# A change to a kernel

A Trainium2 kernel in raw Bass. Each change is traced through the code before it is run; then its result is given, and at the end why.

## The kernel

This version passes the check below. Parts that the changes do not touch are left out, as marked.

~~~python
from contextlib import ExitStack
import concourse.bass as bass
from concourse import mybir
ALU = mybir.AluOpType
ACT = mybir.ActivationFunctionType
AX = mybir.AxisListType
F32 = mybir.dt.float32
BF16 = mybir.dt.bfloat16
EPS = 1e-5
P = 128
def build(nc, x, ln_gamma, ln_beta, in_proj_w, conv_w, conv_b, x_proj_w, dt_proj_w, dt_proj_b, A_log, D,
          out_proj_w, centroids, ln_g, ln_b, w1, b1, w2, b2, out):
    B, L, DM = x.shape
    DI, NS = A_log.shape
    R = dt_proj_w.shape[1]
    K = conv_w.shape[1]
    E, F, _ = w1.shape
    TB = L // P
    NC = DI // P
    NF = F // P
    BC = 2 * NS
    PADL = K - 1
    EXPERTS = 8
    AHEAD = 3
    GROUPS = (tuple(range(B - 1)), (B - 1,))
    NG = len(GROUPS)
    NT = [len(g) * TB + E - 1 for g in GROUPS]
    ROUNDS = [len(g) * TB for g in GROUPS]
    FIRST = [sum(NT[:g]) for g in range(NG + 1)]
    assert DM == P and L == 512 and NS == 16
    rows, n_rows = {}, 0
    for name, count in (("gamma", 1), ("beta", 1), ("conv_b", NC), ("dt_b", NC), ("D", NC), ("ln_g", E),
                        ("ln_b", E), ("cent", E)):
        rows[name] = n_rows
        n_rows += count
    ctx = ExitStack()
    with ctx:
        def sb(name, shape, dt=F32):
            return ctx.enter_context(nc.sbuf_tensor(name, shape, dt))
        def ps(name, shape, dt=F32):
            return ctx.enter_context(nc.psum_tensor(name, shape, dt))
        def sem(name):
            return ctx.enter_context(nc.semaphore(name))
        vec_rows = sb("vec_rows", [n_rows, P])
        win_raw = sb("win_raw", [P, 2 * NC, DM])
        xp_raw = sb("xp_raw", [R + BC, DI])
        dtw_raw = sb("dtw_raw", [P, NC, R])
        wo_raw = sb("wo_raw", [P, DI])
        w1_raw = sb("w1_raw", [P, E * NF, DM])
        w2_raw = sb("w2_raw", [P, E, F])
        convw = sb("convw", [P, NC, K])
        alog = sb("alog", [P, NC, NS])
        b2_sb = sb("b2_sb", [E, DM])
        ident = sb("ident", [P, P])
        pick32 = sb("pick32", [3 * BC, BC])
        pick = sb("pick", [3 * BC, BC], BF16)
        vec = sb("vec", [P, n_rows])
        Aneg = sb("Aneg", [P, NC, NS])
        winT = sb("winT", [P, NC, K, P])
        wzT = sb("wzT", [P, DI])
        xpT = sb("xpT", [P, NC, 3 * BC + R])
        dtwT = sb("dtwT", [P, NC, P])
        woT = sb("woT", [P, NC, DM])
        w1T = w1_raw[:, :, :].rearrange("p (e j) d -> p e (j d)", e=E)
        w2T = w2_raw[:, :, :].rearrange("p e (j d) -> p e j d", j=NF)
        lnb_diag = sb("lnb_diag", [P, E, E])
        b1_split = sb("b1_split", [E, 3, F], BF16)
        b1_rows = sb("b1_rows", [3, E, F], BF16)
        ones16 = sb("ones16", [P, P], BF16)
        before32 = sb("before32", [P, P])
        before = sb("before", [P, P], BF16)
# ... lines 72 to 141 left out
        hh = sb("hh", [P, NF, P])
        b1_sb = hh[0:E, :, :].rearrange("p j s -> p (j s)")
        b1_rest = hn[0:E, :]
        yg = xe
# ... lines 146 to 149 left out
        psF = [ps(f"psF{i}", [P, 512]) for i in range(2)]
        psU = ps("psU", [P, 512])
        psD = ps("psD", [P, 512])
        x_tiles = [nc.dram_tensor(f"x_tiles{g}", [NT[g] * P, DM], F32).ap() for g in range(NG)]
        y_tiles = [nc.dram_tensor(f"y_tiles{g}", [NT[g] * P, DM], F32).ap() for g in range(NG)]
        b1_turn = nc.dram_tensor("b1_turn", [E, 3, F], BF16).ap()
        CHUNKS = [[(lo, min(lo + 4, NT[g])) for lo in range(0, NT[g], 4)] for g in range(NG)]
        S = {}
        for name in """vec_in win_in convw_in xp_in dtw_in wo_in alog_in b2_in w1_in w2_in
                ident_ok pick_ok pads_ok firstw_ok vecT_mm vec_ok tap_ok win_mm win_ok small_mm small_ok
                aexp_ok aneg_ok w1_mm w1_ok w2_mm w2_ok diag_ok b1_mm b1_split_ok b1_turn_in b1_rows_in w1g_ok b1_in
                ones_ok before_ok consts_ok zero_ok tiles_zero rank_ok
                hot16_ok rank_mm slot_ok te_ok xsT_mm xsT_ok up_mm relu_ok hh_mm hh_ok down_mm ys_ok gate_ok
# ... lines 163 to 174 left out
        xs_in = [[sem(f"xs_in{g}_{i}") for i in range(len(CHUNKS[g]))] for g in range(NG)]
        def col(name, i=0):
            return vec[:, rows[name] + i:rows[name] + i + 1]
        FRONT = (("front_moments", 0), ("front_root", 1), ("front_norm", 2), ("front_turn", 3), ("front_conv0", 4),
                 ("front_conv1", 5), ("front_z", 6), ("front_silu", 6), ("front_xproj", 8), ("front_parts", 8),
                 ("front_dt", 9), ("front_abs", 9), ("front_exp", 10), ("front_rounding", 11), ("front_log", 11),
                 ("front_sub", 11), ("front_add", 12), ("front_uD", 12), ("front_dtu", 13), ("front_res", 15))
        TAIL = (("tail_turn", 0), ("tail_proj", 1), ("tail_moments", 1), ("tail_root", 2), ("tail_norm", 2),
                ("tail_xeT", 3), ("tail_base", 3), ("tail_aff", 4), ("tail_choose", 4), ("tail_gate", 5),
                ("tail_rank", 5), ("tail_hot", 6), ("tail_bias", 7))
        LAST = 140
        agenda = [[] for _ in range(LAST + 1)]
        for b in range(1, B):
            for name, at in FRONT:
                agenda[NS * (b - 1) + at].append((name, b))
        routed = []
        for b in range(B):
            begin = NS * (b + 1) + (11 if b < B - 2 else 3 if b < B - 1 else 1)
            for name, at in TAIL:
                agenda[begin + at].append((name, b))
                if name == "tail_rank":
                    for g in range(NG):
                        if b == GROUPS[g][-1]:
                            agenda[begin + at].append(("route", g))
                            agenda[begin + at].append(("scatter", g))
                            agenda[begin + at + 1].append(("load_tiles", g))
                            routed.append(begin + at)
        for e in range(E):
            agenda[EXPERTS + e].append(("turn_expert", e))
        agenda[EXPERTS + E].append(("b1_shift", 0))
        agenda[EXPERTS + E + 1].append(("split_b1", 0))
        at = 0
        done = []
        for g in range(NG):
            at = max(at, routed[g] + 3)
            for m in range(FIRST[g], FIRST[g + 1] + 1):
                agenda[at].append(("tile", (m if m < FIRST[g + 1] else None, m - 1 if m > FIRST[g] else None)))
                at += 1
            done.append(at)
        for g, done in enumerate(done):
            agenda[done].append(("store_tiles", g))
            for i, b in enumerate(GROUPS[g]):
                agenda[done + 2 + i].append(("gather", b))
                agenda[done + 3 + i].append(("finish", b))
                agenda[done + 3 + i].append(("store", b))
        def steps(n, have):
            for name, i in agenda[n]:
                if name in have:
                    have[name](i)
        block = ctx.enter_context(nc.Block())
        @block.sync
        def _(sp_):
            def load_x(b):
                if b >= 2:
                    sp_.wait_ge(S["xh_ok"], b - 1)
                    sp_.wait_ge(S["xres_ok"], b - 1)
                sp_.dma_start(xt[b % 2][:, :, :], x[b].rearrange("(j p) d -> p j d", p=P)).then_inc(x_in[b], 16)
            load_x(0)
            one = [("gamma", ln_gamma), ("beta", ln_beta), ("conv_b", conv_b), ("dt_b", dt_proj_b), ("D", D)]
            for name, v in one:
                n = v.shape[0] // P
                sp_.dma_start(vec_rows[rows[name]:rows[name] + n, :], v.rearrange("(a n) -> a n", n=P))\
                   .then_inc(S["vec_in"], 16)
            for name, v in (("ln_g", ln_g), ("ln_b", ln_b), ("cent", centroids)):
                sp_.dma_start(vec_rows[rows[name]:rows[name] + E, :], v).then_inc(S["vec_in"], 16)
            sp_.dma_start(b1_sb[:, :], b1).then_inc(S["b1_in"], 16)
            load_x(1)
            for e in range(E):
                sp_.dma_start(w1_raw[:, e * NF:(e + 1) * NF, :], w1[e].rearrange("(j p) d -> p j d", p=P))\
                   .then_inc(S["w1_in"], 16)
                sp_.dma_start(w2_raw[:, e, :], w2[e]).then_inc(S["w2_in"], 16)
            sp_.wait_ge(S["zero_ok"], 1)
            for g in range(NG):
                for lo, hi in CHUNKS[g]:
                    sp_.dma_start(x_tiles[g][lo * P:hi * P, :].rearrange("(i p) d -> p i d", p=P), xe[0][:, 0:hi - lo, :])\
                       .then_inc(S["tiles_zero"], 16)
            load_x(2)
            sp_.wait_ge(S["b1_split_ok"], 3)
            sp_.dma_start(b1_turn, b1_split[:, :, :]).then_inc(S["b1_turn_in"], 16)
            sp_.wait_ge(S["b1_turn_in"], 16)
            sp_.dma_start(b1_rows[:, :, :], b1_turn.rearrange("e i f -> i e f")).then_inc(S["b1_rows_in"], 16)
            load_x(3)
            def load_tiles(g):
                sp_.wait_ge(scattered[g], 16 * TB * len(GROUPS[g]))
                if g:
                    sp_.wait_ge(S["xsT_mm"], FIRST[g])
                for (lo, hi), xs_ok in zip(CHUNKS[g], xs_in[g]):
                    sp_.dma_start(xs[:, lo:hi, :], x_tiles[g][lo * P:hi * P, :].rearrange("(i p) d -> p i d", p=P))\
                       .then_inc(xs_ok, 16)
            def store_tiles(g):
                for lo, hi in CHUNKS[g]:
                    sp_.wait_ge(S["ys_ok"], FIRST[g] + hi)
                    sp_.dma_start(y_tiles[g][lo * P:hi * P, :].rearrange("(i p) d -> p i d", p=P), ys[:, lo:hi, :])\
                       .then_inc(y_stored[g], 16)
            have = dict(load_tiles=load_tiles, store_tiles=store_tiles)
            for n in range(LAST + 1):
                steps(n, have)
        @block.tensor
        def _(pe):
            def turn_weights_0():
                pe.wait_ge(S["ident_ok"], 2)
                pe.wait_ge(S["vec_in"], 16 * 8)
                pe.transpose(psF[0][:, 0:n_rows], vec_rows[:, :], ident[0:n_rows, 0:n_rows])\
                  .then_inc(S["vecT_mm"], 1)
                for c in range(NC):
                    pe.wait_ge(S["tap_ok"], K * (c + 1))
                    bank = (psU, psD)[c]
                    for k in range(K):
                        t = pe.transpose(bank[:, k * P:(k + 1) * P], win_tap[:, c, k, :], ident[:, :])
                    t.then_inc(S["win_mm"], 1)
                for c in range(NC):
                    t = pe.transpose(psF[1][:, c * P:(c + 1) * P], win_raw[:, NC + c, :], ident[:, :])
                t.then_inc(S["win_mm"], 1)
                pe.wait_ge(S["xp_in"], 16)
                pe.wait_ge(S["dtw_in"], 16)
                pe.wait_ge(S["wo_in"], 16)
                pe.wait_ge(S["vec_ok"], 1)
                pe.wait_ge(S["win_ok"], 1)
                for c in range(NC):
                    pe.transpose(psF[0][:, c * 64:c * 64 + R + BC], xp_raw[:, c * P:(c + 1) * P],
                                 ident[0:R + BC, 0:R + BC])
                    pe.transpose(psU[0:R, c * P:(c + 1) * P], dtw_raw[:, c, :], ident[:, :])
                for c in range(NC):
                    t = pe.transpose(psF[0][:, 128 + c * P:128 + (c + 1) * P], wo_raw[:, c * P:(c + 1) * P],
                                     ident[:, :])
                t.then_inc(S["small_mm"], 1)
            def turn_expert(e):
                pe.wait_ge(S["w1_in"], 16 * E)
                pe.wait_ge(S["w2_in"], 16 * E)
                if e == 0:
                    pe.wait_ge(S["u_ok"], 2 * 2)
                else:
                    pe.wait_ge(S["w1_ok"], e)
                for j in range(NF):
                    t = pe.transpose(psU[:, j * P:(j + 1) * P], w1_raw[:, e * NF + j, :], ident[:, :])
                t.then_inc(S["w1_mm"], 1)
                if e:
                    pe.wait_ge(S["w2_ok"], e)
                for j in range(NF):
                    t = pe.transpose(psD[:, j * P:(j + 1) * P], w2_raw[:, e, j * P:(j + 1) * P], ident[:, :])
                t.then_inc(S["w2_mm"], 1)
            def b1_shift(_):
                pe.wait_ge(S["w1_ok"], E)
                pe.wait_ge(S["diag_ok"], 1)
                pe.wait_ge(S["b1_in"], 16)
                for e in range(E):
                    pe.matmul(psU[0:E, :], lnb_diag[:, e, :], w1T[:, e, :], start=(e == 0), stop=False)
                pe.matmul(psU[0:E, :], ident[0:E, 0:E], b1_sb[:, :], start=False, stop=True).then_inc(S["b1_mm"], 1)
            def front_turn(b):
                if b == 0:
                    pe.wait_ge(S["small_ok"], 4)
                elif b != 2:
                    pe.wait_ge(S["u_ok"], 2 * b)
                else:
                    pe.wait_ge(S["b1_split_ok"], 3)
                pe.wait_ge(S["xh_ok"], b + 1)
                for j in range(TB):
                    t = pe.transpose(psU[:, j * P:(j + 1) * P], xh[:, j, :], ident[:, :])
                t.then_inc(S["hT_mm"], 1)
            def front_conv(b, c):
                pe.wait_ge(S["hT_ok"], b + 1)
                if c == 0:
                    if b == 0:
                        pe.wait_ge(S["win_ok"], 2)
                        pe.wait_ge(S["pads_ok"], 1)
                    elif b != 2:
                        pe.wait_ge(S["u_ok"], 2 * b)
                    else:
                        pe.wait_ge(S["w2_ok"], E)
                bank = (psD, psU)[c]
                for k in range(K):
                    t = pe.matmul(bank[:, :], winT[:, c, k, :], hT[:, k:k + L], start=(k == 0), stop=(k == K - 1))
                t.then_inc(S["conv_mm"], 1)
            def front_z(b):
                for i in range(2):
# ... lines 350 to 355 left out
                    for j in range(2):
                        t = pe.matmul(psF[i][:, j * DI:(j + 1) * DI],
                                      hT[:, PADL + (2 * i + j) * P:PADL + (2 * i + j + 1) * P], wzT[:, :],
                                      start=True, stop=True)
                    t.then_inc(S["z_mm"], 1)
            def front_xproj(b):
                pe.wait_ge(S["u_ok"], 2 * b + 2)
                pe.wait_ge(S["zs_ok"], 2 * b + 1)
                for c in range(NC):
                    t = pe.matmul(psF[0][0:3 * BC + R, :], xpT[:, c, :], u[:, c, :], start=(c == 0), stop=(c == NC - 1))
                t.then_inc(S["xp_mm"], 1)
            def front_dt(b):
                pe.wait_ge(S["dtlow_ok"], b + 1)
                pe.wait_ge(S["parts_ok"], b + 1)
                pe.wait_ge(S["zs_ok"], 2 * b + 2)
                for c in range(NC):
                    pe.matmul(psF[c][:, :], dtwT[3 * BC:3 * BC + R, c, :], dtlow[3 * BC:3 * BC + R, :],
                              start=True, stop=True).then_inc(S["dt_mm"], 1)
            def spread_B(n):
                b, s = divmod(n, NS)
                pe.wait_ge(S["parts_ok"], b + 1)
                if n:
                    pe.wait_ge(S["dBu_ok"], n)
                pe.matmul(psB[:, :], pick[:, s:s + 1].broadcast_to([3 * BC, P]), parts[b % 2][:, :], start=True, stop=True)\
                  .then_inc(S["Bb_mm"], 1)
            def spread_C(n):
                b, s = divmod(n, NS)
                if n:
                    pe.wait_ge(S["Cb_ok"], n)
                pe.matmul(psC[:, :], pick[:, NS + s:NS + s + 1].broadcast_to([3 * BC, P]), parts[b % 2][:, :], start=True, stop=True)\
                  .then_inc(S["Cb_mm"], 1)
            def add_up(src, first):
                for j in range(TB):
                    for c in range(NC):
                        t = pe.matmul(psY[:, j, c * P:(c + 1) * P], src[:, c, j * P:(j + 1) * P], ident[:, :],
                                      start=first and j % 2 == 0 and c == 0, stop=True, is_transpose=True,
                                      skip_group_check=True)
                return t
            def sum_state(n):
                b, s = divmod(n, NS)
                if s == 0:
                    if b:
                        pe.wait_ge(S["yz_ok"], b)
                    pe.wait_ge(S["uD_ok"], 2 * b + 2)
                    add_up(uD, True)
                pe.wait_ge(S["hC_ok"], n + 1)
                add_up(hC[n % AHEAD], False).then_inc(S["sum_mm"], 1)
            def tail_turn(b):
                pe.wait_ge(S["yz_ok"], b + 1)
                pe.wait_ge(S["rv_ok"], 2 * min(b + 3, B))
                if b:
                    pe.wait_ge(S["b2_ok"], b)
                for c in range(NC):
                    for j in range(TB):
                        t = pe.transpose(psF[c][:, j * P:(j + 1) * P], yz[:, j, c * P:(c + 1) * P], ident[:, :])
                    t.then_inc(S["yzT_mm"], 1)
            def tail_proj(b):
                pe.wait_ge(S["yzT_ok"], 2 * b + 2)
                for j in range(TB):
                    for c in range(NC):
                        t = pe.matmul(psF[0][:, j * DM:(j + 1) * DM], yzT[:, c, j * P:(j + 1) * P], woT[:, c, :],
                                      start=(c == 0), stop=(c == NC - 1))
                t.then_inc(S["op_mm"], 1)
            def tail_xeT(b):
                pe.wait_ge(S["xe_ok"], b + 1)
                for j in range(TB):
                    t = pe.transpose(psF[1][:, j * P:(j + 1) * P], xe[b][:, j, :], ident[:, :])
                t.then_inc(S["xeT_mm"], 1)
            def tail_aff(b):
                pe.wait_ge(S["xeT_ok"], b + 1)
                pe.wait_ge(S["x1_ok"], b + 1)
                for j in range(TB):
                    t = pe.matmul(psF[0][:, j * E:(j + 1) * E], xeT[:, j * P:(j + 1) * P],
                                  vec[:, rows["cent"]:rows["cent"] + E], start=True, stop=True)
                t.then_inc(S["aff_mm"], 1)
# ... lines 431 to 442 left out
            def tail_hot(b):
                pe.wait_ge(S["hot_ok"], b + 1)
                for j in range(TB):
                    t = pe.transpose(psF[1][0:E, j * P:(j + 1) * P], hot[b][:, j, :], ident[:, :])
                t.then_inc(S["hotT_mm"], 1)
            def tail_bias(b):
                pe.wait_ge(S["hotT_ok"], b + 1)
                pe.wait_ge(S["b2_in"], 16)
                pe.wait_ge(S["rank_ok"], b + 1)
                for j in range(TB):
                    t = pe.matmul(psF[0][:, j * DM:(j + 1) * DM], hotT[:, j * P:(j + 1) * P], b2_sb[:, :],
                                  start=True, stop=True)
                t.then_inc(S["b2_mm"], 1)
            expert = {}
            def take(m):
# ... lines 458 to 461 left out
                if m == 0:
                    pe.wait_ge(S["u_ok"], 2 * B)
                    pe.wait_ge(S["b1_rows_in"], 16)
                    pe.wait_ge(S["w1g_ok"], E)
                    pe.wait_ge(S["ones_ok"], 1)
                for (lo, hi), xs_ok in zip(CHUNKS[g], xs_in[g]):
                    if i == lo:
                        pe.wait_ge(xs_ok, 16)
                if m:
                    pe.wait_ge(S["relu_ok"], m)
                pe.transpose(psU[:, 0:P], xs[:, i, :], ident[:, :]).then_inc(S["xsT_mm"], 1)
                expert[m] = pe.value_load(te[g][0:1, i:i + 1], min_val=0, max_val=E - 1)
            def tile(pair):
                m, d = pair
                if m is not None:
                    take(m)
                if d is not None:
                    pe.wait_ge(S["relu_ok"], d + 1)
                    if d:
                        pe.wait_ge(S["ys_ok"], d)
                    for j in range(NF):
                        t = pe.transpose(psD[:, j * P:(j + 1) * P], hn[:, j * P:(j + 1) * P], ident[:, :])
                    t.then_inc(S["hh_mm"], 1)
                if m is not None:
                    pe.wait_ge(S["xsT_ok"], m + 1)
                    pe.matmul(psU[:, :], ones16[0:3, :], b1_rows[:, bass.ds(expert[m], 1), :],
                              start=True, stop=False)
                    pe.matmul(psU[:, :], xsT[:, :], w1T[:, bass.ds(expert[m], 1), :], start=False, stop=True)\
                      .then_inc(S["up_mm"], 1)
                if d is not None:
                    pe.wait_ge(S["hh_ok"], d + 1)
                    for j in range(NF):
                        t = pe.matmul(psD[:, 0:DM], hh[:, j, :], w2T[:, bass.ds(expert[d], 1), j, :],
                                      start=(j == 0), stop=(j == NF - 1))
                    t.then_inc(S["down_mm"], 1)
            have = dict(tail_turn=tail_turn, tail_proj=tail_proj, tail_xeT=tail_xeT, tail_aff=tail_aff,
                        tail_rank=tail_rank, tail_hot=tail_hot, tail_bias=tail_bias, tile=tile, turn_expert=turn_expert,
                        b1_shift=b1_shift, front_turn=front_turn,
                        front_conv0=lambda b: front_conv(b, 0), front_conv1=lambda b: front_conv(b, 1), front_z=front_z, front_xproj=front_xproj, front_dt=front_dt)
            turn_weights_0()
            front_turn(0)
            front_conv(0, 0)
            front_conv(0, 1)
            front_z(0)
            front_xproj(0)
            front_dt(0)
            spread_B(0)
            spread_C(0)
            for n in range(LAST + 1):
                if n + 1 < B * NS:
                    spread_B(n + 1)
                    spread_C(n + 1)
                if 1 <= n <= B * NS and n % NS != 1:
                    sum_state(n - 1)
                steps(n, have)
                if n < B * NS and n % NS == 1:
                    sum_state(n - 1)
        @block.scalar
        def _(act):
            for dst, src, name in (
                    (win_raw[:, :, :], in_proj_w.rearrange("(j p) d -> p j d", p=P), "win_in"),
                    (convw[:, :, :], conv_w.rearrange("(c p) k -> p c k", p=P), "convw_in"),
                    (xp_raw[:, :], x_proj_w, "xp_in"),
                    (dtw_raw[:, :, :], dt_proj_w.rearrange("(c p) r -> p c r", p=P), "dtw_in"),
                    (wo_raw[:, :], out_proj_w, "wo_in"),
                    (alog[:, :, :], A_log.rearrange("(c p) s -> p c s", p=P), "alog_in"),
                    (b2_sb[:, :], b2, "b2_in")):
                act.dma_start(dst, src).then_inc(S[name], 16)
            def weights_0():
                act.preload_act_table_set("natural_log_exp_and_others")
                act.wait_ge(S["vecT_mm"], 1)
                act.activation(vec[:, :], psF[0][:, 0:n_rows], ACT.Copy).then_inc(S["vec_ok"], 1)
                act.wait_ge(S["alog_in"], 16)
                act.activation(Aneg[:, :, :], alog[:, :, :], ACT.Exp).then_inc(S["aexp_ok"], 1)
                for c in range(NC):
                    act.wait_ge(S["win_mm"], c + 1)
                    act.activation(winT[:, c, :, :].rearrange("p k e -> p (k e)"), (psU, psD)[c][:, :], ACT.Copy)\
                       .then_inc(S["win_ok"], 1)
                act.wait_ge(S["win_mm"], 3)
                act.activation(wzT[:, :], psF[1][:, 0:DI], ACT.Copy).then_inc(S["win_ok"], 1)
            def expert_weights(e):
                act.wait_ge(S["w1_mm"], e + 1)
                act.activation(w1T[:, e, :], psU[:, :], ACT.Copy).then_inc(S["w1_ok"], 1)
                act.wait_ge(S["w2_mm"], e + 1)
                act.activation(w2T[:, e, :, :].rearrange("p j d -> p (j d)"), psD[:, :], ACT.Copy)\
                   .then_inc(S["w2_ok"], 1)
            roots = [0]
            def root(v2, ln, y, v_ok, y_ok, b):
                act.wait_ge(v_ok, b + 1)
                roots[0] += 1
                act.activation(ln[:, :, :], v2[:, :, :], ACT.Ln).then_inc(S["lny_ok"], 1)
                act.wait_ge(S["lny_ok"], roots[0])
                act.activation(y[:, :, :], ln[:, :, :], ACT.Exp, scale=-0.5).then_inc(y_ok, 1)
            def front_root(b):
                root(vv, lny[0], yy, S["vv_ok"], S["y_ok"], b)
            def tail_root(b):
                root(vv2, lny[1], yy2, S["vv2_ok"], S["y2_ok"], b)
            def front_res(b):
                act.wait_ge(S["stat_ok"], b + 1)
                if b >= 2:
                    act.wait_ge(S["x1_ok"], b - 1)
                for j in range(TB):
                    t = act.activation(xres[b % 2][:, j, :], xt[b % 2][:, j, :], ACT.Identity,
                                       bias=sc2[:, j:j + 1], scale=sc1[:, j:j + 1])
                t.then_inc(S["xres_ok"], 1)
            def front_hT(b):
                act.wait_ge(S["hT_mm"], b + 1)
                if b == 0:
                    act.wait_ge(S["vec_ok"], 1)
                else:
                    act.wait_ge(S["z_mm"], 2 * b)
                act.activation(hT[:, PADL:], psU[:, :], ACT.Identity, bias=col("beta"), scale=col("gamma"))\
                   .then_inc(S["hT_ok"], 1)
            def front_silu(b):
# ... lines 576 to 578 left out
                for c in range(NC):
                    act.wait_ge(S["conv_mm"], 2 * b + c + 1)
                    act.activation(u[:, c, :], (psD, psU)[c][:, :], ACT.Silu, bias=col("conv_b", c))\
                       .then_inc(S["u_ok"], 1)
                if b >= 2:
# ... lines 584 to 589 left out
            def front_uD(b):
                if b:
                    act.wait_ge(S["sum_mm"], (b - 1) * NS + 1)
                act.wait_ge(S["u_ok"], 2 * b + 2)
                for c in range(NC):
                    act.activation(uD[:, c, :], u[:, c, :], ACT.Copy, scale=col("D", c))\
                       .then_inc(S["uD_ok"], 1)
            def front_abs(b):
                if b:
                    act.wait_ge(S["tv_ok"], b)
                if b >= 2:
                    act.wait_ge(S["dA_ok"], 2 * (b - 1) * NS)
                for c in range(NC):
                    act.wait_ge(S["dt_mm"], 2 * b + c + 1)
                    act.activation(av[:, c, :], psF[c][:, :], ACT.Abs, bias=col("dt_b", c)).then_inc(S["av_ok"], 1)
                    act.activation(dt[b % 2][:, c, :], psF[c][:, :], ACT.Relu, bias=col("dt_b", c))\
                       .then_inc(S["rv_ok"], 1)
            def front_exp(b):
                if b:
                    act.wait_ge(S["lw_ok"], b)
                act.wait_ge(S["av_ok"], 2 * b + 2)
                act.activation(zz[:, :, :], av[:, :, :], ACT.Exp, scale=-1.0).then_inc(S["zz_ok"], 1)
                act.wait_ge(S["zz_ok"], b + 1)
                act.wait_ge(S["parts_ok"], b + 1)
                act.activation(ww[:, :, :], zz[:, :, :], ACT.Copy, bias=1.0).then_inc(S["ww_ok"], 1)
            def front_log(b):
                if b:
                    act.wait_ge(S["dt_ok"], b)
                act.wait_ge(S["ww_ok"], b + 1)
                act.preload_act_table_set("natural_log")
                act.activation(lw[:, :, :], ww[:, :, :], ACT.Ln).then_inc(S["lw_ok"], 1)
                act.preload_act_table_set("natural_log_exp_and_others")
            def decay(n):
                b, s = divmod(n, NS)
                if s == 0:
                    act.wait_ge(S["dt_ok"], b + 1)
                if n == 0:
                    act.wait_ge(S["aneg_ok"], 1)
                if n >= AHEAD:
                    act.wait_ge(S["h_ok"], 2 * (n - AHEAD + 1))
                for c in range(NC):
                    act.activation(dA[n % AHEAD][:, c, :], dt[b % 2][:, c, :], ACT.Exp, scale=Aneg[:, c, s:s + 1])\
                       .then_inc(S["dA_ok"], 1)
            def copy_C(n):
                act.wait_ge(S["Cb_mm"], n + 1)
                if n >= 2:
                    act.wait_ge(S["hC_ok"], n - 1)
                act.activation(Cb[n % 2][:, :], psC[:, :], ACT.Copy).then_inc(S["Cb_ok"], 1)
            def tail_yzT(b):
                if b:
                    act.wait_ge(S["op_mm"], b)
                for c in range(NC):
                    act.wait_ge(S["yzT_mm"], 2 * b + c + 1)
                    act.activation(yzT[:, c, :], psF[c][:, :], ACT.Copy).then_inc(S["yzT_ok"], 1)
            def tail_xeT(b):
                act.wait_ge(S["xeT_mm"], b + 1)
                if b:
                    act.wait_ge(S["aff_mm"], b)
                act.activation(xeT[:, :], psF[1][:, :], ACT.Copy).then_inc(S["xeT_ok"], 1)
            def tail_base(b):
                act.wait_ge(S["nr_ok"], b + 1)
                act.wait_ge(S["x1_ok"], b + 1)
                for j in range(TB):
                    t = act.activation(base[b][:, j, :], x1[:, j, :], ACT.Identity, bias=nr[:, 1, j:j + 1],
                                       scale=nr[:, 0, j:j + 1])
                t.then_inc(S["base_ok"], 1)
            def tail_gate(b):
                act.wait_ge(S["mx_ok"], b + 1)
                act.activation(gex[:, :], mx[:, :], ACT.Exp, scale=-1.0).then_inc(S["gex_ok"], 1)
            def tail_hotT(b):
                act.wait_ge(S["hotT_mm"], b + 1)
                if b:
                    act.wait_ge(S["b2_mm"], b)
                act.activation(hotT[:, :], psF[1][0:E, :], ACT.Copy).then_inc(S["hotT_ok"], 1)
            def tile(pair):
                m, d = pair
                if m is not None:
                    act.wait_ge(S["xsT_mm"], m + 1)
                    if m:
                        act.wait_ge(S["up_mm"], m)
                    act.activation(xsT[:, :], psU[:, 0:P], ACT.Copy).then_inc(S["xsT_ok"], 1)
                    act.wait_ge(S["up_mm"], m + 1)
                    if m:
                        act.wait_ge(S["hh_mm"], m)
                    act.activation(hn[:, :], psU[:, :], ACT.Relu).then_inc(S["relu_ok"], 1)
                if d is not None:
                    g = 0 if d < FIRST[1] else 1
# ... lines 677 to 680 left out
            def store(b):
                act.wait_ge(S["res_ok"], b + 1)
                act.dma_start(out[b].rearrange("(j p) d -> p j d", p=P), res[b][:, :, :]).then_inc(stored[b], 16)
# ... lines 684 to 700 left out
            for n in range(LAST + 1):
                if n + 1 < B * NS:
                    copy_C(n + 1)
                if n + 2 < B * NS:
                    decay(n + 2)
                steps(n, have)
# ... lines 707 to 709 left out
        def _(dve):
            chain = [0]
            def link(t):
                chain[0] += 1
                t.then_inc(S["dve_chain"], 1)
                dve.wait_ge(S["dve_chain"], chain[0])
            def weights_0():
                dve.memset(hT[:, 0:PADL], 0.0).then_inc(S["pads_ok"], 1)
                for e in range(E):
                    t = dve.memset(firstw[:, :, e:e + 1], float(E - e))
                t.then_inc(S["firstw_ok"], 1)
                dve.memset(xe[0][:, :, :], 0.0).then_inc(S["zero_ok"], 1)
                dve.memset(one_e[:, :], 1.0)
                for i in range(ROUNDS[0]):
                    dve.memset(rounds[:, :, i:i + 1], float(P * i))
                for i in range(NT[0]):
                    t = dve.memset(tile_no[:, i, :], float(i))
                t.then_inc(S["consts_ok"], 1)
                dve.memset(ones16[:, :], 1.0).then_inc(S["ones_ok"], 1)
                link(dve.memset(lnb_diag[:, :, :], 0.0))
                dve.wait_ge(S["win_in"], 16)
                dve.wait_ge(S["convw_in"], 16)
                for c in range(NC):
                    for k in range(K):
                        dve.tensor_scalar(win_tap[:, c, k, :], win_raw[:, c, :], convw[:, c, k:k + 1], None, ALU.mult)\
                           .then_inc(S["tap_ok"], 1)
                dve.wait_ge(S["vec_ok"], 1)
                dve.tensor_copy(lnb_diag[:, :, :].rearrange("p a b -> p (a b)")[:, 0:E * E:E + 1],
                                vec[:, rows["ln_b"]:rows["ln_b"] + E]).then_inc(S["diag_ok"], 1)
                dve.wait_ge(S["aexp_ok"], 1)
                dve.tensor_scalar(Aneg[:, :, :], Aneg[:, :, :], -1.0, None, ALU.mult).then_inc(S["aneg_ok"], 1)
            def weights_1():
                dve.wait_ge(S["pick_ok"], 1 + 3)
                dve.tensor_copy(pick[:, :], pick32[:, :])\
                   .then_inc(S["pick_ok"], 1)
                dve.wait_ge(S["before_ok"], 2)
                dve.tensor_copy(before[:, :], before32[:, :]).then_inc(S["before_ok"], 1)
                dve.wait_ge(S["small_mm"], 1)
                xp = psF[0][:, 0:NC * 64].rearrange("p (c r) -> p c r", c=NC)
                for i in range(3):
                    t = dve.tensor_copy(xpT[:, :, i * BC:(i + 1) * BC], xp[:, :, R:R + BC])
                t.then_inc(S["small_ok"], 1)
                dve.tensor_copy(xpT[:, :, 3 * BC:3 * BC + R], xp[:, :, 0:R]).then_inc(S["small_ok"], 1)
                dve.tensor_copy(dtwT[3 * BC:3 * BC + R, :, :].rearrange("p c d -> p (c d)"), psU[0:R, 0:NC * P])\
                   .then_inc(S["small_ok"], 1)
                dve.tensor_copy(woT[:, :, :].rearrange("p c d -> p (c d)"), psF[0][:, 128:128 + NC * P])\
                   .then_inc(S["small_ok"], 1)
            def split_b1(_):
                dve.wait_ge(S["b1_mm"], 1)
                dve.tensor_copy(b1_split[:, 0, :], psU[0:E, :]).then_inc(S["b1_split_ok"], 1)
                dve.wait_ge(S["b1_split_ok"], 1)
                link(dve.tensor_tensor(b1_rest[:, :], psU[0:E, :], b1_split[:, 0, :], ALU.subtract))
                dve.tensor_copy(b1_split[:, 1, :], b1_rest[:, :]).then_inc(S["b1_split_ok"], 1)
                dve.wait_ge(S["b1_split_ok"], 2)
                link(dve.tensor_tensor(b1_rest[:, :], b1_rest[:, :], b1_split[:, 1, :], ALU.subtract))
                dve.tensor_copy(b1_split[:, 2, :], b1_rest[:, :]).then_inc(S["b1_split_ok"], 1)
                for e in range(E):
                    dve.tensor_scalar(w1T[:, e, :], w1T[:, e, :], col("ln_g", e), None, ALU.mult)\
                       .then_inc(S["w1g_ok"], 1)
            def moments(src, st, m, v2, ok):
                for j in range(TB):
                    t = dve.bn_stats(st[:, j, :], src[:, j, :])
                link(t)
                for j in range(TB):
                    t = dve.bn_aggr(m[:, j, :], st[:, j, :])
                link(t)
                link(dve.tensor_scalar(v2[:, 0, :], m[:, :, 1], EPS, None, ALU.add))
                dve.scalar_tensor_tensor(out=v2[:, 1, :], in0=v2[:, 0, :], scalar=EPS, in1=m[:, :, 1],
                                         op0=ALU.mult, op1=ALU.add).then_inc(ok, 1)
            def newton(v2, y, r2):
                link(dve.tensor_tensor(r2[:, :, :], y[:, :, :], y[:, :, :], ALU.mult))
                link(dve.tensor_tensor(r2[:, :, :], r2[:, :, :], v2[:, :, :], ALU.mult))
                link(dve.tensor_scalar(r2[:, :, :], r2[:, :, :], -0.5, 1.5, ALU.mult, ALU.add))
                link(dve.tensor_tensor(r2[:, :, :], r2[:, :, :], y[:, :, :], ALU.mult))
            def front_moments(b):
                dve.wait_ge(x_in[b], 16)
                moments(xt[b % 2], bst, mv, vv, S["vv_ok"])
            def front_norm(b):
                dve.wait_ge(S["y_ok"], b + 1)
                newton(vv, yy, rs)
                if b:
                    dve.wait_ge(S["xres_ok"], b)
                    dve.wait_ge(S["hT_mm"], b)
                dve.scalar_tensor_tensor(out=sc2[:, :], in0=mv[:, :, 0], scalar=-1.0, in1=rs[:, 0, :],
                                         op0=ALU.mult, op1=ALU.mult)
                dve.tensor_scalar(sc1[:, :], rs[:, 0, :], 1.0, None, ALU.add).then_inc(S["stat_ok"], 1)
                for j in range(TB):
                    t = dve.tensor_scalar(xh[:, j, :], xt[b % 2][:, j, :], mv[:, j, 0:1], rs[:, 1, j:j + 1],
                                          ALU.subtract, ALU.mult)
                t.then_inc(S["xh_ok"], 1)
            def front_parts(b):
# ... lines 801 to 805 left out
                if b >= 2:
                    dve.wait_ge(S["Bb_mm"], (b - 1) * NS)
                    dve.wait_ge(S["Cb_mm"], (b - 1) * NS)
                pt = parts[b % 2]
                link(dve.tensor_copy(pt[:, :], psF[0][0:3 * BC, :]))
# ... lines 811 to 816 left out
            def front_rounding(b):
                dve.wait_ge(S["ww_ok"], b + 1)
                dve.scalar_tensor_tensor(out=zz[:, :, :].rearrange("p c t -> p (c t)"),
                                         in0=ww[:, :, :].rearrange("p c t -> p (c t)"), scalar=-1.0,
                                         in1=zz[:, :, :].rearrange("p c t -> p (c t)"), op0=ALU.add, op1=ALU.subtract)\
                   .then_inc(S["nc_ok"], 1)
            def inject(n):
                b, s = divmod(n, NS)
                if s == 0:
                    dve.wait_ge(S["dtu_ok"], b + 1)
                dve.wait_ge(S["Bb_mm"], n + 1)
                if n >= 2:
                    dve.wait_ge(S["h_ok"], 2 * (n - 1))
                dve.tensor_tensor(dBu[n % 2][:, :, :], dtu[b % 2][:, :, :],
                                  psB[:, :].unsqueeze(1).broadcast_to([P, NC, L]), ALU.mult).then_inc(S["dBu_ok"], 1)
            def scan(n):
                dve.wait_ge(S["dBu_ok"], n + 1)
                if n >= 2:
                    dve.wait_ge(S["hC_ok"], n - 1)
                for c in range(NC):
                    dve.wait_ge(S["dA_ok"], 2 * n + c + 1)
                    dve.tensor_tensor_scan(hs[n % 2][:, c, :], dA[n % AHEAD][:, c, :], dBu[n % 2][:, c, :], 0.0,
                                           ALU.mult, ALU.add).then_inc(S["h_ok"], 1)
            def tail_yz(b):
                dve.wait_ge(S["sum_mm"], (b + 1) * NS)
                if b:
                    dve.wait_ge(S["yzT_mm"], 2 * b)
                for i in range(2):
                    t = dve.tensor_tensor(yz[:, 2 * i:2 * i + 2, :], psY[:, 2 * i:2 * i + 2, :],
                                          zs[b % 2][:, 2 * i:2 * i + 2, :], ALU.mult)
                t.then_inc(S["yz_ok"], 1)
            def tail_x1(b):
                dve.wait_ge(S["op_mm"], b + 1)
                dve.wait_ge(S["xres_ok"], b + 1)
                if b:
                    dve.wait_ge(S["base_ok"], b)
                if b:
                    dve.wait_ge(S["xe_ok"], b)
                dve.tensor_tensor(x1[:, :, :].rearrange("p j d -> p (j d)"), psF[0][:, :],
                                  xres[b % 2][:, :, :].rearrange("p j d -> p (j d)"), ALU.add).then_inc(S["x1_ok"], 1)
                dve.wait_ge(S["x1_ok"], b + 1)
                moments(x1, bst2, mv2, vv2, S["vv2_ok"])
            def tail_norm(b):
# ... lines 860 to 862 left out
                dve.scalar_tensor_tensor(out=nr[:, 1, :], in0=mv2[:, :, 0], scalar=-1.0, in1=rs2[:, 0, :],
                                         op0=ALU.mult, op1=ALU.mult).then_inc(S["nr_ok"], 1)
                link(dve.tensor_tensor(nr[:, 2, :], rs2[:, 0, :], rs2[:, 1, :], ALU.mult))
                link(dve.tensor_tensor(nr[:, 2, :], nr[:, 2, :], vv2[:, 1, :], ALU.mult))
# ... lines 867 to 890 left out
            def tail_gate(b):
                dve.wait_ge(S["gex_ok"], b + 1)
                g = gate[b]
                link(dve.tensor_scalar(g[:, :], gex[:, :], 1.0, None, ALU.add))
                dve.reciprocal(g[:, :], g[:, :]).then_inc(S["gate_ok"], 1)
            def tail_rank(b):
# ... lines 897 to 900 left out
                if before_b:
                    link(dve.tensor_tensor(place[:, :, :], ranks,
                                           count[b - 1][:, :].unsqueeze(1).broadcast_to([P, TB, E]), ALU.add))
                    dve.tensor_tensor(count[b][:, :], counts, count[b - 1][:, :], ALU.add).then_inc(S["rank_ok"], 1)
                    link(dve.tensor_tensor(place[:, :, :], place[:, :, :], hot[b][:, :, :], ALU.mult))
                else:
                    link(dve.tensor_tensor(place[:, :, :], ranks, hot[b][:, :, :], ALU.mult))
                    dve.tensor_copy(count[b][:, :], counts).then_inc(S["rank_ok"], 1)
                link(dve.tensor_reduce(rank[b][:, :], place[:, :, :], AX.X, ALU.add))
            def route(g):
# ... lines 911 to 915 left out
                link(dve.tensor_reduce(tiles[:, :], more[:, :, 0:n_rounds], AX.X, ALU.add))
                link(dve.tensor_tensor_scan(ends[:, :], one_e[:, :], tiles[:, :], 0.0, ALU.mult, ALU.add))
                link(dve.tensor_scalar(ends128[:, :], ends[:, :], float(P), None, ALU.mult))
                link(dve.scalar_tensor_tensor(out=start[:, :], in0=tiles[:, :], scalar=-float(P), in1=ends128[:, :],
                                              op0=ALU.mult, op1=ALU.add))
                for b in GROUPS[g]:
                    link(dve.tensor_tensor(place[:, :, :], start[:, :].unsqueeze(1).broadcast_to([P, TB, E]),
                                           hot[b][:, :, :], ALU.mult))
                    link(dve.tensor_reduce(slotf[:, :], place[:, :, :], AX.X, ALU.add))
                    dve.tensor_tensor(slot[b][:, :], slotf[:, :], rank[b][:, :], ALU.add).then_inc(S["slot_ok"], 1)
# ... lines 926 to 928 left out
                link(dve.tensor_reduce(te_f[:, 0:n_tiles], past[:, 0:n_tiles, :], AX.X, ALU.add))
                dve.tensor_scalar(te[g][:, :], te_f[:, 0:n_tiles], float(E - 1), None, ALU.min).then_inc(S["te_ok"], 1)
            def tail_b2(b):
                dve.wait_ge(S["b2_mm"], b + 1)
                dve.wait_ge(S["base_ok"], b + 1)
                dve.wait_ge(S["gate_ok"], b + 1)
                for j in range(TB):
                    t = dve.scalar_tensor_tensor(out=base[b][:, j, :], in0=psF[0][:, j * DM:(j + 1) * DM],
                                                 scalar=gate[b][:, j:j + 1], in1=base[b][:, j, :],
                                                 op0=ALU.mult, op1=ALU.add)
                t.then_inc(S["b2_ok"], 1)
            def tile(pair):
                d = pair[1]
                if d is not None:
                    dve.wait_ge(S["hh_mm"], d + 1)
                    if d:
                        dve.wait_ge(S["down_mm"], d)
                    dve.tensor_copy(hh[:, :, :].rearrange("p j s -> p (j s)"), psD[:, :]).then_inc(S["hh_ok"], 1)
            def finish(b):
                dve.wait_ge(gathered[b], 16 * TB)
                dve.wait_ge(S["b2_ok"], b + 1)
                for j in range(TB):
                    t = dve.scalar_tensor_tensor(out=res[b][:, j, :], in0=yg[b][:, j, :],
                                                 scalar=gate[b][:, j:j + 1], in1=base[b][:, j, :],
                                                 op0=ALU.mult, op1=ALU.add)
                t.then_inc(S["res_ok"], 1)
            have = dict(tail_moments=tail_x1, tail_norm=tail_norm, tail_choose=tail_choose,
                        tail_gate=tail_gate, tail_rank=tail_rank, route=route, tail_bias=tail_b2, tile=tile,
                        finish=finish, split_b1=split_b1,
                        front_moments=front_moments, front_norm=front_norm, front_parts=front_parts,
                        front_rounding=front_rounding)
            weights_0()
            front_moments(0)
            front_norm(0)
            weights_1()
            front_parts(0)
            front_rounding(0)
            inject(0)
            for n in range(LAST + 1):
                if n + 1 < B * NS:
                    inject(n + 1)
                if n > NS and n % NS == 1 and n <= B * NS + 1:
                    tail_yz(n // NS - 1)
                if n < B * NS:
                    scan(n)
                steps(n, have)
        @block.gpsimd
        def _(pool):
            pool.memset(ident[:, :], 0.0).then_inc(S["ident_ok"], 1)
            pool.memset(pick32[:, :], 0.0).then_inc(S["pick_ok"], 1)
            pool.wait_ge(S["ident_ok"], 1)
            pool.affine_select(out=ident[:, :], in_=ident[:, :], compare_op=ALU.not_equal, fill=1.0, base=0,
                               pattern=[[-1, P]], channel_multiplier=1).then_inc(S["ident_ok"], 1)
            for i in range(3):
                pool.wait_ge(S["pick_ok"], i + 1)
                pool.affine_select(out=pick32[:, :], in_=pick32[:, :], compare_op=ALU.not_equal, fill=1.0,
                                   base=-BC * i, pattern=[[-1, BC]], channel_multiplier=1).then_inc(S["pick_ok"], 1)
            pool.memset(before32[:, :], 1.0).then_inc(S["before_ok"], 1)
            pool.wait_ge(S["before_ok"], 1)
            pool.affine_select(out=before32[:, :], in_=before32[:, :], compare_op=ALU.is_gt, fill=0.0, base=0,
                               pattern=[[1, P]], channel_multiplier=-1).then_inc(S["before_ok"], 1)
            flat = "p c t -> p (c t)"
            def front_sub(b):
                pool.wait_ge(S["nc_ok"], b + 1)
                pool.wait_ge(S["rv_ok"], 2 * b + 2)
                pool.tensor_tensor(dt[b % 2][:, :, :].rearrange(flat), dt[b % 2][:, :, :].rearrange(flat),
                                   zz[:, :, :].rearrange(flat), ALU.subtract).then_inc(S["tv_ok"], 1)
            def front_add(b):
                pool.wait_ge(S["tv_ok"], b + 1)
                pool.wait_ge(S["lw_ok"], b + 1)
                pool.tensor_tensor(dt[b % 2][:, :, :].rearrange(flat), dt[b % 2][:, :, :].rearrange(flat),
                                   lw[:, :, :].rearrange(flat), ALU.add).then_inc(S["dt_ok"], 1)
            def front_dtu(b):
                pool.wait_ge(S["dt_ok"], b + 1)
                pool.wait_ge(S["u_ok"], 2 * b + 2)
                if b >= 2:
                    pool.wait_ge(S["dBu_ok"], (b - 1) * NS)
                pool.tensor_tensor(dtu[b % 2][:, :, :].rearrange(flat), dt[b % 2][:, :, :].rearrange(flat),
                                   u[:, :, :].rearrange(flat), ALU.mult).then_inc(S["dtu_ok"], 1)
            def read_out(n):
                pool.wait_ge(S["Cb_ok"], n + 1)
                pool.wait_ge(S["h_ok"], 2 * n + 2)
                if n >= AHEAD:
                    pool.wait_ge(S["sum_mm"], n - AHEAD + 1)
                pool.tensor_tensor(hC[n % AHEAD][:, :, :], hs[n % 2][:, :, :],
                                   Cb[n % 2][:, :].unsqueeze(1).broadcast_to([P, NC, L]), ALU.mult)\
                    .then_inc(S["hC_ok"], 1)
            def scatter(g):
                if g == 0:
                    pool.wait_ge(S["tiles_zero"], 16 * sum(len(c) for c in CHUNKS))
                for b in GROUPS[g]:
                    pool.wait_ge(S["slot_ok"], b + 1)
                    pool.wait_ge(S["xe_ok"], b + 1)
                    for j in range(TB):
                        pool.indirect_dma_start(
                            out=x_tiles[g], out_offset=bass.IndirectOffsetOnAxis(ap=slot[b][:, j:j + 1], axis=0),
                            in_=xe[b][:, j, :], in_offset=None).then_inc(scattered[g], 16)
            def gather(b):
                g = [b in group for group in GROUPS].index(True)
                pool.wait_ge(y_stored[g], 16 * len(CHUNKS[g]))
                pool.wait_ge(scattered[g], 16 * TB * len(GROUPS[g]))
                for j in range(TB):
                    pool.indirect_dma_start(
                        out=yg[b][:, j, :], out_offset=None, in_=y_tiles[g],
                        in_offset=bass.IndirectOffsetOnAxis(ap=slot[b][:, j:j + 1], axis=0))\
                        .then_inc(gathered[b], 16)
# ... lines 1035 to 1043 left out
_INS = ['L0_attn_x', 'L0_attn_ln_gamma', 'L0_attn_ln_beta', 'L0_attn_in_proj_w', 'L0_attn_conv_w', 'L0_attn_conv_b',
# ... lines 1045 to 1047 left out
_OUTS = [((4, 512, 128), 'float32')]
def kernel(**inputs):
# ... lines 1050 to 1055 left out
    for name in _INS:
        a = _np.ascontiguousarray(inputs[name])
        arrays[f"in_{name}_dram"] = a
        args.append(nc.dram_tensor(f"in_{name}_dram", a.shape, _mybir.dt.from_np(a.dtype), kind="ExternalInput").ap())
    for i, (shape, dtype) in enumerate(_OUTS):
        dt = _mybir.dt.from_np(_np.dtype(dtype))
        args.append(nc.dram_tensor(f"out_{i}_dram", shape, dt, kind="ExternalOutput").ap())
# ... lines 1063 to 1067 left out
~~~

## The check

Each version is built for the chip and then run in the instruction-level simulator with its race detector on. The run must end, and the outputs must be finite and agree with the reference within bounds. A version can fail by a data race, a semaphore race, a deadlock, NaN or inf, wrong values, a read of memory that it has not written, or a refusal by the build. The simulator fills memory that was never written with NaN and refuses most reads of bytes that still belong to an earlier tile.

## Change 1, to the kernel above

~~~diff
--- before.py
+++ after.py
@@ -21,6 +21,7 @@
     BC = 2 * NS
     PADL = K - 1
     EXPERTS = 8
+    LAG = 2
     AHEAD = 3
     GROUPS = (tuple(range(B - 1)), (B - 1,))
     NG = len(GROUPS)
@@ -201,8 +202,9 @@
                             routed.append(begin + at)
         for e in range(E):
             agenda[EXPERTS + e].append(("turn_expert", e))
-        agenda[EXPERTS + E].append(("b1_shift", 0))
-        agenda[EXPERTS + E + 1].append(("split_b1", 0))
+            agenda[EXPERTS + E + e // 3].append(("b1_shift", e))
+            agenda[EXPERTS + E + 4 + e].append(("gamma_w1", e))
+        agenda[EXPERTS + E + 3].append(("split_b1", 0))
         at = 0
         done = []
         for g in range(NG):
@@ -313,13 +315,15 @@
                 for j in range(NF):
                     t = pe.transpose(psD[:, j * P:(j + 1) * P], w2_raw[:, e, j * P:(j + 1) * P], ident[:, :])
                 t.then_inc(S["w2_mm"], 1)
-            def b1_shift(_):
-                pe.wait_ge(S["w1_ok"], E)
-                pe.wait_ge(S["diag_ok"], 1)
-                pe.wait_ge(S["b1_in"], 16)
-                for e in range(E):
-                    pe.matmul(psU[0:E, :], lnb_diag[:, e, :], w1T[:, e, :], start=(e == 0), stop=False)
-                pe.matmul(psU[0:E, :], ident[0:E, 0:E], b1_sb[:, :], start=False, stop=True).then_inc(S["b1_mm"], 1)
+            def b1_shift(e):
+                if e == 0:
+                    pe.wait_ge(S["w1_ok"], E)
+                    pe.wait_ge(S["diag_ok"], 1)
+                    pe.wait_ge(S["b1_in"], 16)
+                pe.matmul(psU[0:E, :], lnb_diag[:, e, :], w1T[:, e, :], start=(e == 0), stop=False)
+                if e == E - 1:
+                    pe.matmul(psU[0:E, :], ident[0:E, 0:E], b1_sb[:, :], start=False, stop=True)\
+                      .then_inc(S["b1_mm"], 1)
             def front_turn(b):
                 if b == 0:
                     pe.wait_ge(S["small_ok"], 4)
@@ -511,11 +515,14 @@
                 if n + 1 < B * NS:
                     spread_B(n + 1)
                     spread_C(n + 1)
-                if 1 <= n <= B * NS and n % NS != 1:
-                    sum_state(n - 1)
+                if LAG <= n < B * NS and n % NS != LAG:
+                    sum_state(n - LAG)
+                if n == B * NS:
+                    for i in range(n - LAG, n):
+                        sum_state(i)
                 steps(n, have)
-                if n < B * NS and n % NS == 1:
-                    sum_state(n - 1)
+                if n < B * NS and n % NS == LAG:
+                    sum_state(n - LAG)
         @block.scalar
         def _(act):
             for dst, src, name in (
@@ -763,9 +770,9 @@
                 dve.wait_ge(S["b1_split_ok"], 2)
                 link(dve.tensor_tensor(b1_rest[:, :], b1_rest[:, :], b1_split[:, 1, :], ALU.subtract))
                 dve.tensor_copy(b1_split[:, 2, :], b1_rest[:, :]).then_inc(S["b1_split_ok"], 1)
-                for e in range(E):
-                    dve.tensor_scalar(w1T[:, e, :], w1T[:, e, :], col("ln_g", e), None, ALU.mult)\
-                       .then_inc(S["w1g_ok"], 1)
+            def gamma_w1(e):
+                dve.tensor_scalar(w1T[:, e, :], w1T[:, e, :], col("ln_g", e), None, ALU.mult)\
+                   .then_inc(S["w1g_ok"], 1)
             def moments(src, st, m, v2, ok):
                 for j in range(TB):
                     t = dve.bn_stats(st[:, j, :], src[:, j, :])
@@ -954,7 +961,7 @@
                 t.then_inc(S["res_ok"], 1)
             have = dict(tail_moments=tail_x1, tail_norm=tail_norm, tail_choose=tail_choose,
                         tail_gate=tail_gate, tail_rank=tail_rank, route=route, tail_bias=tail_b2, tile=tile,
-                        finish=finish, split_b1=split_b1,
+                        finish=finish, split_b1=split_b1, gamma_w1=gamma_w1,
                         front_moments=front_moments, front_norm=front_norm, front_parts=front_parts,
                         front_rounding=front_rounding)
             weights_0()
@@ -967,8 +974,10 @@
             for n in range(LAST + 1):
                 if n + 1 < B * NS:
                     inject(n + 1)
-                if n > NS and n % NS == 1 and n <= B * NS + 1:
+                if NS < n < B * NS and n % NS == LAG:
                     tail_yz(n // NS - 1)
+                if n == B * NS:
+                    tail_yz(B - 1)
                 if n < B * NS:
                     scan(n)
                 steps(n, have)
~~~

### Trace

**Step 1. Hunks.**
- H1: adds `LAG = 2`.
- H2: the agenda gets `b1_shift(e)` at step 16 + e//3, `gamma_w1(e)` at 20 + e and `split_b1` at 19. `EXPERTS = 8` and `range(8)` on the vector rows give E = 8 from `16 * 8` loads only indirectly; E = 8 is taken from the kernel name `r8` and `EXPERTS`.
- - H3: `b1_shift` issues one matmul per call into psU, and the last call the closing one with `b1_sb` too; touches `w1_ok`, `diag_ok`, `b1_in`, `b1_mm`.
- H4: the PE loop calls `sum_state(n - 2)`; touches psY, hC, uD, `yz_ok`, `uD_ok`, `hC_ok`, `sum_mm`.
- H5, H6: the scaling of w1T moves into `gamma_w1` on DVE; touches `w1g_ok`.
- H7: `tail_yz` runs at n % 16 == 2, and at n = 64.

Sizes: B = 4, NS = 16, B·NS = 64, NC = 2.

**Step 2. The open psU group, steps 16 to 18.** FRONT for b = 1 fills steps 0–15; b = 2 starts at 16. `b1_shift` 0–2 run at 16, 3–5 at 17, 6–7 at 18. Does another matmul touch psU between? PE at 16–18 runs the spreads (psB, psC) and `sum_state` (psY). `front_turn(2)` is at 19; `front_conv1(1)` was at 5; `turn_expert(7)` was at 15, and `w1_ok >= E` covers its copy. The Trainium skill, "PSUM — Partial Sum Buffer", says `first_mm` clears the bits only of the bank that holds the output. `start=(e == 0)` opens once; the group is intact.

**Step 3. `split_b1` at 19.** PE step 19: `front_turn(2)` waits `b1_split_ok >= 3`. DVE iteration 19 runs `inject(20)`, `scan(19)`, then `split_b1`. `inject(20)` needs `Bb_mm >= 21`, from `spread_B(20)`, issued at the top of PE iteration 19, before the steps. `scan(19)` needs `hC_ok >= 18`, `read_out(17)`, which needs `sum_mm >= 15`: `sum_state(14)` at PE iteration 16. `b1_mm` rises at 18. DVE is never held by PE step 19 or later here, so no cycle forms; the third increment also follows both psU reads.

**Step 4. `gamma_w1(e)`, steps 20–27.** It writes w1T[e], read by PE's shift matmuls. DVE waited `b1_mm >= 1` at step 19; that increment sits on the last matmul. The same page says MATMULs start and complete in program order. `take(0)` waits `w1g_ok >= E`, still 8 increments. ScalarE's writes of w1T precede through `w1_ok >= E` on PE. Ordered both ways.

**Step 5. Coverage of `sum_state`.** n = 2..63 gives states 0..61, with n = 2, 18, 34, 50 (states 0, 16, 32, 48) after the steps. n = 64 gives 62 and 63. Each state once, ascending; `sum_mm` ends at 64. `tail_yz(b)` runs at 18, 34, 50, 64 for b = 0..3; `yz_ok` reaches 4.

**Step 6. Slack with AHEAD = 3.** The call order of `read_out` on Pool and the Pool loop are left out. `read_out(n)` waits `sum_mm >= n - 2`, state n−3, issued at PE iteration n−1. PE iteration n opens with `spread_B(n+1)`, waiting `dBu_ok >= n+1` (`inject(n)`, DVE iteration n−1), and `spread_C(n+1)`, waiting `copy_C(n)`, which waits `hC_ok >= n-1`: `read_out(n-2)`, needing state n−5. `sum_state(n-2)` needs the same `read_out(n-2)`, which needs `scan(n-2)`. `scan(n)` needs `read_out(n-2)`. No wait here points to a later iteration. The hC slot n % 3 stays guarded by the unchanged `sum_mm` wait.

**Step 7. Batch boundary, n = 18.** DVE: `inject(19)` needs `spread_B(19)`, top of PE 18, which needs `inject(18)` from DVE 17. `tail_yz(0)` needs `sum_mm >= 16`: state 15, PE iteration 17, needing `read_out(15)`. PE then runs steps(18), then `sum_state(16)`, waiting `yz_ok >= 1` and `uD_ok >= 4`. `yz_ok` comes from DVE 18 before `scan(18)`. ScalarE `front_uD(1)` at step 12 waits `sum_mm >= 1`, issued at PE 2. For n = 34, `front_uD(2)` at 28 waits `sum_mm >= 17`, from PE 18. The chain resolves.

**Step 8. Other waiters on `yz_ok` and zs.** Tail starts: b = 0 at 16+11 = 27, b = 1 at 43, b = 2 at 48+3 = 51, b = 3 at 64+1 = 65. `tail_turn(2)` at 51 needs `yz_ok >= 3`, DVE 50: earlier. `tail_turn(3)` at 65 needs `tail_yz(3)` at 64. `front_silu` for b ≥ 2 writes zs at step 22 and 38; its waits are left out, but `tail_yz(0)` at 18 and `tail_yz(1)` at 34 still come first in the agenda.

**Step 9. `tail_yz(b)` waits `yzT_mm >= 2b`.** b = 1 at 34 needs `tail_turn(0)` at 27. b = 2 at 50 needs `tail_turn(1)` at 43. b = 3 at 64 needs `tail_turn(2)` at 51. PE at 50: steps hold `tail_bias(1)` (43+7), waiting `hotT_ok >= 2`, `rank_ok >= 2` (DVE 48), before `sum_state(48)`. DVE `tail_b2(1)` at step 50 follows `tail_yz(2)` and `scan(50)`, and `tail_yz(2)` needs only state 47 from PE 49. At 34, `tail_bias(0)` behaves alike. `scan(50)` needs `read_out(48)`, needing state 45. No wait reaches forward.

**Step 10. The end, n = 64.** PE: `sum_state(62)`, `(63)` need `hC_ok >= 63, 64`. `read_out(63)` needs `scan(63)` (DVE 63), `copy_C(63)` (ACT 62) and `sum_mm >= 61`, state 60 at PE 62. `read_out(62)` needs state 59. DVE `tail_yz(3)` at 64 waits `sum_mm >= 64`, now ahead of DVE steps(64); PE issues both sums before its own steps(64). Group 0 is routed at 51+5 = 56, so tiles start at 59. Can a PE tile at steps ≤ 63 need DVE step 64? PE tile (m, d) at step n waits `hh_ok >= d+1` from the DVE tile of the same step n, and `ys_ok >= d` from the step before. PE step 63 thus needs DVE step 63, before `tail_yz(3)`. If Pool issues `read_out(63)` in iteration 63 or 64 ahead of steps needing DVE 64, nothing blocks; Pool's printed steps near there are `scatter(0)` at 56 and `scatter(1)` at 70, neither in the way.

**Step 11. psY and legality.** `tail_yz(b)` reads psY after `sum_mm >= 16(b+1)`; the next write, `add_up(uD, True)`, waits `yz_ok >= b`. No operand, engine or buffer is new; `have` on DVE lists `gamma_w1`.

**Step 12. Forecast.** No step found a cycle, race or miscount. The riskiest new access is `gamma_w1` overwriting w1T against PE's reads, closed by `dve.wait_ge(S["b1_mm"], 1)` in `split_b1`; next is the psU group spread over three steps, which nothing disturbs. Residual doubt lies in the unprinted Pool loop and `front_silu` waits. The version should pass.

Verdict before the run: it passes the check (chance of passing: 88 in 100).

### Result

The version passed the check.

## Why change 1 passed

A near version deadlocked:

~~~text
DeadlockException: Deadlock detected!
simulate(): machine quiescent with 7 timeline(s) still parked — deadlock:
  Core 0: DVE waits for PE, PE waits for DVE.
  Core 0: DVE is stuck at I-5310 (EventSemaphore, just before kernel.py:950): hh_mm (Sem148) is 5 and must be >= 6. PE I-1834 (Matmult, kernel.py:487) would add 1, but comes 17 instructions after I-1809, where PE is stuck; 24 more instructions would add to it.
  Core 0: PE is stuck at I-1809 (EventSemaphore, just before kernel.py:414): yz_ok (Sem184) is 3 and must be >= 4. DVE I-5315 (TensorTensor, kernel.py:849) would add 1, but comes 4 instructions after I-5310, where DVE is stuck.
[cut]
~~~

From that version to this one:

~~~diff
--- before.py
+++ after.py
@@ -516,6 +516,9 @@
                     spread_B(n + 1)
                     spread_C(n + 1)
-                if LAG <= n < B * NS + LAG and n % NS != LAG:
+                if LAG <= n < B * NS and n % NS != LAG:
                     sum_state(n - LAG)
+                if n == B * NS:
+                    for i in range(n - LAG, n):
+                        sum_state(i)
                 steps(n, have)
                 if n < B * NS and n % NS == LAG:
@@ -972,6 +975,8 @@
                 if n + 1 < B * NS:
                     inject(n + 1)
-                if n > NS and n % NS == LAG and n <= B * NS + LAG:
+                if NS < n < B * NS and n % NS == LAG:
                     tail_yz(n // NS - 1)
+                if n == B * NS:
+                    tail_yz(B - 1)
                 if n < B * NS:
                     scan(n)
~~~

The tight spot is the last batch. With B = 4 and NS = 16, `tail_turn(3)` sits at step 65 (`begin` = 64 + 1) and opens with `pe.wait_ge(S["yz_ok"], b + 1)`, a wait for 4. The rule comes from the code: a wait holds everything issued after it on that engine's stream, so `tail_yz(3)` must stand on DVE ahead of any DVE wait for PE work of step 65.

The near version applied the lag uniformly: `n % NS == LAG and n <= B * NS + LAG` puts `tail_yz(3)` at n = 66. Group 0 is routed at 56, tiles start at 59, and step 65 holds the pair (6, 5). DVE's `tile` waits `hh_mm >= d + 1`, that is 6; PE issues those transposes after `tail_turn(3)`, which the agenda lists first. The message matches: `hh_mm` is 5 and must be >= 6, `yz_ok` is 3 and must be >= 4.

Here `if n == B * NS: tail_yz(B - 1)` moves the call to 64. It waits `sum_mm >= 64`, so `for i in range(n - LAG, n): sum_state(i)` issues states 62 and 63 ahead of PE's steps at 64. The original kernel ran `tail_yz(3)` at 65, before `steps(65)`, which protected it.

The trace in hindsight. Steps 8 and 10 decided it: `tail_turn(3)` at 65 needs `tail_yz(3)` at 64, and both last sums precede PE's steps at 64.

Step 9 holds: `tail_bias(0)` falls at 27 + 7 = 34. Step 1 is false in citing `range(8)` on the vector rows: the printed code has none, and `16 * 8` counts the eight DMAs into `vec_rows`, not E. In step 11, `yz_ok >= b` uses the b of the next batch; after `tail_yz(b)` the wait is for b + 1.

Step 1 guessed E = 8 from `r8` and `EXPERTS`, which the printed code uses only as an agenda offset; the shape is not printed. Steps 6, 8 and 10 rested on the left-out Pool loop and `front_silu` waits. The pass settles those doubts for the simulator; a chip run is not run.

To carry over. When a lag moves a producer later in a step-ordered agenda, recount the last batch separately, since its consumer offset may be shorter. Check that the producer still precedes, on its own engine, every wait for work that the consumer's engine issues after the consuming wait.
